# A change to a kernel

A Trainium2 kernel in raw Bass. Each change is traced through the code before it is run; then its result is given, and at the end why.

## The inputs

From the reference program:

~~~python
kernel_name = 'mk_decoder_preln_d2_seqx_r8_7ea5e7'
~~~

The reference program's inputs, by name, type and shape:

~~~text
x: float32 [32, 128, 128]
ctx_1024: float32 [32, 128, 128]
mask_1x1xSxS2_fk0: float32 [1, 1, 128, 128]
L0_attn_w_qkv: float32 [384, 128]
L0_attn_w_out: float32 [128, 128]
L0_xattn_Wo: float32 [128, 128]
L0_ffn_gate_kernel: float32 [128, 16]
L0_ffn_gate_bias: float32 [16]
L0_ffn_w_gate: float32 [16, 128, 64]
L0_ffn_w_up: float32 [16, 128, 64]
L0_ffn_w_down: float32 [16, 64, 128]
L0_ffn_sw_gate: float32 [128, 128]
L0_ffn_sw_up: float32 [128, 128]
L0_ffn_sw_down: float32 [128, 128]
L1_attn_Wq: float32 [128, 128]
L1_attn_Wk: float32 [128, 128]
L1_attn_Wv: float32 [128, 128]
L1_attn_Wo: float32 [128, 128]
L1_xattn_Wq: float32 [128, 128]
L1_xattn_Wk: float32 [128, 128]
L1_xattn_Wv: float32 [128, 128]
L1_xattn_Wo: float32 [128, 128]
L1_xattn_bo: float32 [128]
L1_ffn_gate: float32 [128, 8]
L1_ffn_experts_w1: float32 [8, 128, 512]
L1_ffn_experts_w2: float32 [8, 512, 128]
L1_ffn_experts_w3: float32 [8, 128, 512]
~~~

## The kernel

This version passes the check below. Parts that the changes do not touch are left out, as marked.

~~~python
from contextlib import ExitStack
import numpy as np
import concourse.bass as bass
from concourse import mybir
F32 = mybir.dt.float32
BF16 = mybir.dt.bfloat16
I32 = mybir.dt.int32
ALU = mybir.AluOpType
ACT = mybir.ActivationFunctionType
AX = mybir.AxisListType
B, S, D = 32, 128, 128
H, HD = 16, 8
GB = 4
# ... lines 14 to 19 stand in the diff
MASKED = -1e9
SLOTS = 6
STACK = SLOTS * HD
ONE_SIDE = (0, 0, 0, 1, 1, 2)
OTHER_SIDE = (0, 1, 2, 0, 1, 0)
PAIRS = H // 2
LN_EPS = 1e-5
DEN_EPS = 1e-8
E1, M1 = 16, 64
E2, M2 = 8, 512
C1 = E1 * M1 // 128
KEEP2 = 2
TOKENS = B * S
ROW = D + 2
DEST, WEIGHT = D, D + 1
REGION = TOKENS + S
TILES = TOKENS * KEEP2 // S + E2
GROUP_SENT = 16 * GB * KEEP2
QT = 4
TABLE_STEPS = 17
FAR = 65536.0
W1_LOADS = 21
SELF, CROSS, MOE, LINEAR, MASKX, ROUTE, ADD = range(7)
CHUNKS = {MOE: C1 + 1}
ATTN = (SELF, CROSS, LINEAR, MASKX)
STARTS = {"xupd": 1}
PARTS_AT = {
    SELF:   {0: (0, 1), 1: (2,), 2: (3,), 5: (5,)},
    CROSS:  {0: (0,), 1: (1,)},
    LINEAR: {0: (0, 1), 1: (2,), 2: (3,), 3: (4,), 5: (5,)},
    MASKX:  {0: (0,), 1: (1,), 2: (2,), 3: (3,), 5: (5,)},
}
PER_GROUP = {
# ... lines 53 to 59 left out
    "xTe":    (1, 0, 1, 1, 1, 1, 0),
    "ctx":    (0, 16, 0, 0, 16, 0, 0),
    "cT":     (0, 1, 0, 0, 1, 0, 0),
    "cTe":    (0, 0, 0, 0, 1, 0, 0),
    "q":      (1, 0, 0, 1, 1, 0, 0),
    "qe":     (1, 1, 0, 1, 1, 0, 0),
    "qf":     (0, 0, 0, 1, 0, 0, 0),
    "qr":     (1, 1, 0, 1, 1, 0, 0),
    "qp":     (2, 2, 0, 2, 2, 0, 0),
    "qst":    (96, 96, 0, 96, 96, 0, 0),
    "k":      (1, 0, 0, 1, 1, 0, 0),
    "ke":     (1, 1, 0, 1, 1, 0, 0),
    "kf":     (0, 0, 0, 1, 0, 0, 0),
    "kr":     (1, 1, 0, 1, 1, 0, 0),
    "kp":     (2, 2, 0, 2, 2, 0, 0),
    "kst":    (96, 96, 0, 96, 96, 0, 0),
    "phi":    (0, 0, 0, 4, 0, 0, 0),
    "v":      (1, 0, 0, 1, 1, 0, 0),
    "ve":     (1, 1, 0, 1, 1, 0, 0),
    "spread": (64, 64, 0, 64, 64, 0, 0),
# ... lines 80 to 87 stand in the diff
    "pv":     (UN, UN, 0, UN, UN, 0, 0),
    "ot":     (GB, GB, 0, GB, GB, 0, 0),
    "oq":     (GB, GB, 0, GB, GB, 0, 0),
    "den":    (0, 0, 0, GB, 0, 0, 0),
    "rden":   (GB, GB, 0, GB, GB, 0, 0),
    "on":     (GB, GB, 0, GB, GB, 0, 0),
    "oT":     (1, 1, 0, 1, 1, 0, 0),
    "oTe":    (1, 1, 0, 1, 1, 0, 0),
    "y":      (1, 1, 0, 1, 1, 0, 0),
    "bias":   (0, 0, 0, 0, 1, 0, 0),
    "lg":     (0, 0, 1, 0, 0, 1, 0),
    "lge":    (0, 0, 0, 0, 0, 1, 0),
    "route":  (0, 0, 25, 0, 0, 18, 0),
    "rexp":   (0, 0, 1, 0, 0, 1, 0),
    "comb":   (0, 0, 1, 0, 0, 0, 0),
    "combT":  (0, 0, 1, 0, 0, 0, 0),
    "combTe": (0, 0, 1, 0, 0, 0, 0),
    "pay":    (0, 0, 0, 0, 0, 2, 0),
    "payw":   (0, 0, 0, 0, 0, 1, 0),
# ... lines 107 to 109 left out
    "back":   (0, 0, 0, 0, 0, 0, 32),
# ... lines 111 to 120 left out
def decoder(nc, x, ctx, mask, w_qkv, w_out, x0_wo, gate1, bias1, w_gate1, w_up1, w_down1, s_gate1,
            s_up1, s_down1, l_wq, l_wk, l_wv, l_wo, m_wq, m_wk, m_wv, m_wo, m_bo, gate2, e_w1, e_w2,
            e_w3, ident, causal, tri, sel1, before_t, starts, steps, dests, padding, out):
    with ExitStack() as stack:
        def sb(name, shape, dt=F32):
            return stack.enter_context(nc.sbuf_tensor(name, shape, dt))
        def ps(name, shape, dt=F32):
            return stack.enter_context(nc.psum_tensor(name, shape, dt))
        def semaphore(name):
            return stack.enter_context(nc.semaphore("s_" + name))
# ... lines 131 to 139 left out
        s_cT = semaphore("cT")
        s_cTe = semaphore("cTe")
        s_q = semaphore("q")
        s_qe = semaphore("qe")
        s_qf = semaphore("qf")
        s_qr = semaphore("qr")
        s_qp = semaphore("qp")
        s_qst = semaphore("qst")
        s_k = semaphore("k")
        s_ke = semaphore("ke")
        s_kf = semaphore("kf")
        s_kr = semaphore("kr")
        s_kp = semaphore("kp")
        s_kst = semaphore("kst")
        s_phi = semaphore("phi")
        s_v = semaphore("v")
        s_ve = semaphore("ve")
        s_spread = semaphore("spread")
        s_s = semaphore("s")
# ... lines 159 to 165 stand in the diff
        s_pv = semaphore("pv")
        s_ot = semaphore("ot")
        s_oq = semaphore("oq")
        s_den = semaphore("den")
        s_rden = semaphore("rden")
        s_on = semaphore("on")
        s_oT = semaphore("oT")
        s_oTe = semaphore("oTe")
        s_y = semaphore("y")
        s_bias = semaphore("bias")
        s_lg = semaphore("lg")
        s_lge = semaphore("lge")
        s_route = semaphore("route")
        s_rexp = semaphore("rexp")
        s_comb = semaphore("comb")
        s_combT = semaphore("combT")
        s_combTe = semaphore("combTe")
        s_gate = semaphore("gate")
        s_up = semaphore("up")
# ... lines 185 to 196 left out
        s_back = semaphore("back")
# ... lines 198 to 212 left out
        def at(name, st, g, k):
            rate = PER_GROUP[name]
            value = STARTS.get(name, 0) + NG * sum(rate[:st]) + rate[st] * g + k
            return max(value, 0) if isinstance(value, int) else value
# ... lines 217 to 231 left out
        score = ps("score", [128, 2, UW])
        turned = ps("turned", [128, UW])
        front = ps("front", [128, GT])
        back = ps("back", [128, GT])
# ... lines 236 to 252 left out
        T = work[:, 0:4 * UW].rearrange("p (r c) -> p r c", r=4)
        PT = work[:, 4 * UW:6 * UW].rearrange("p (r c) -> p r c", r=2)
        OT = work[:, 6 * UW:7 * UW].rearrange("p (r c) -> p r c", r=2)
        O = work[:, 7 * UW:8 * UW].rearrange("p (r b c) -> p r b c", r=2, b=GB)
        OdT = work[:, 8 * UW:9 * UW].rearrange("p (r c) -> p r c", r=2)
        sg = work[:, 0:GT * 2].rearrange("p (r c) -> p r c", r=2)
        gu = work[:, GT * 2:GT * 4].rearrange("p (r c) -> p r c", r=2)
        hid = work[:, GT * 4:GT * 6].rearrange("p (r c) -> p r c", r=2)
        wide = work[:, GT * 6:GT * 10]
        wraw = sb("wraw", [128, 9, D])
        wT = sb("wT", [128, 9, D])
        wm = sb("wm", [128, 4, D])
        bo = sb("bo", [128, D])
        mneg = sb("mneg", [128, D])
        cm = sb("cm", [128, D])
        idf = sb("idf", [128, 128])
        idb = sb("idb", [128, 128], BF16)
        tr = sb("tr", [128, 16, 16])
        stats = sb("stats", [128, GB, 6])
        mv = sb("mv", [128, 2, GB, 2])
        veps = sb("veps", [128, GB])
# ... lines 274 to 280 stand in the diff
        gw = {MOE: sb("gw1", [128, E1]), ROUTE: sb("gw2", [128, E2])}
        earlier = sb("earlier", [128, 2, 128], BF16)
        start_r = sb("start_r", [128, E2])
        base = sb("base", [128, E2])
        step_r = sb("step_r", [128, 32 + TILES])
        dest = sb("dest", [128, B, KEEP2])
        chosen = sb("chosen", [128, 2, GB * E2], BF16)
        indexf = sb("indexf", [128, GB, KEEP2])
        index = sb("index", [128, 2, GB, KEEP2], I32)
        yindex = sb("yindex", [128, QT], I32)
        tl = sb("tl", [1, 8, TILES])
        table = sb("table", [1, 2 * TILES + E2], I32)
        bias_r = sb("bias_r", [128, E1])
        wg1 = sb("wg1", [128, E1 * M1 + 128])
        wu1 = sb("wu1", [128, E1 * M1 + 128])
        wd1 = sb("wd1", [128, C1 + 1, D])
        wg2 = heavy[:, 0:WE]
        wu2 = heavy[:, WE:2 * WE]
        wd2 = heavy[:, 2 * WE:3 * WE]
# ... lines 300 to 345 left out
        def _(sp):
# ... lines 347 to 355 left out
            sp.dma_start(bo[:, :], m_bo.rearrange("(a d) -> a d", a=1).broadcast_to([128, D])).then_inc(s_w1, 16)
            sp.dma_start(mneg[:, :], mask[0, 0]).then_inc(s_w1, 16)
            sp.dma_start(cm[:, :], causal).then_inc(s_w1, 16)
            sp.dma_start(tr[:, :, :], tri.rearrange("(a j) i -> a j i", a=1).broadcast_to([128, 16, 16])).then_inc(s_w1, 16)
            sp.dma_start(gw[MOE][:, :], gate1).then_inc(s_w1, 16)
            sp.dma_start(gw[ROUTE][:, :], gate2).then_inc(s_w1, 16)
            sp.dma_start(start_r[:, :], starts.rearrange("(a e) -> a e", a=1).broadcast_to([128, E2])).then_inc(s_w1, 16)
            sp.dma_start(base[:, :], starts.rearrange("(a e) -> a e", a=1).broadcast_to([128, E2])).then_inc(s_w1, 16)
            sp.dma_start(step_r[:, :], steps.rearrange("(a e) -> a e", a=1).broadcast_to([128, 32 + TILES])).then_inc(s_w1, 16)
            sp.dma_start(dest[:, :, :], dests).then_inc(s_w1, 16)
            sp.dma_start(routed[E2 * REGION:, :], padding[E2 * S:, :]).then_inc(s_pad, 16)
            sp.dma_start(bias_r[:, :], bias1.rearrange("(a d) -> a d", a=1).broadcast_to([128, E1])).then_inc(s_w1, 16)
# ... lines 368 to 373 left out
            def context(st, g, p):
                sp.wait_ge(s_cT, at("cT", st, g - 1, 0))
                settle(sp, "sp")
                if st == CROSS:
# ... lines 378 to 383 left out
            def slots(st, op, part):
                side = ONE_SIDE if op == (QRY if st == LINEAR else KEY) else OTHER_SIDE
                to = staged[op].rearrange("(h s d) t -> s h d t", s=SLOTS, d=HD)
                return [(to[i], parts[:, op, part, :]) for i in range(SLOTS) if side[i] == part]
            def stack_up(st, op, p):
                rows = staged[op].rearrange("(a i r) t -> i r a t", i=2, r=STACK)
                if op == (QRY if st == LINEAR else KEY):
# ... lines 391 to 430 left out
            def spreading(st, g, p):
                if st == CROSS:
# ... lines 433 to 438 left out
            for st in ATTN:
                if st in (CROSS, MASKX):
                    context(st, 0, 0)
                spreading(st, 0, 0)
                def body(g, p, first, last):
                    if not last:
                        if st in (CROSS, MASKX):
# ... lines 446 to 448 left out
            sp.wait_ge(s_s, at("s", MASKX, NG, 0))
# ... lines 450 to 469 left out
            def bring(g, p):
                sp.wait_ge(s_xupd, at("xupd", ADD, g - 1, 0))
                settle(sp, "sp")
                sp.wait_ge(s_back, at("back", ADD, g, 0))
# ... lines 474 to 490 left out
        def _(pool):
# ... lines 492 to 502 left out
            def values(st, g, p):
                pool.wait_ge(s_ctx, at("ctx", st, g, 16))
                pool.wait_ge(s_pv, at("pv", st, g - 1, 0))
                settle(pool, "pool")
                pool.tensor_copy(V[:, p, :, :, 0:HD], crow[:, p, :, :].rearrange("p b (h d) -> p b h d", d=HD)).then_inc(s_ve, 1)
            def query_parts(st, g):
                pool.wait_ge(s_qr, at("qr", st, g, 1))
                pool.wait_ge(s_qst, at("qst", st, g, 0))
                settle(pool, "pool")
                pool.tensor_copy(parts[:, QRY, 1, :], rest[:, QRY, :]).then_inc(s_qp, 1)
                pool.wait_ge(s_qp, at("qp", st, g, 1))
                pool.tensor_tensor(parts[:, QRY, 2, :], rest[:, QRY, :], parts[:, QRY, 1, :], ALU.subtract).then_inc(s_qp, 1)
            def key_parts(st, g):
                pool.wait_ge(s_kr, at("kr", st, g, 1))
                pool.wait_ge(s_kst, at("kst", st, g, 0))
                settle(pool, "pool")
                pool.tensor_copy(parts[:, KEY, 1, :], rest[:, KEY, :]).then_inc(s_kp, 1)
                pool.wait_ge(s_kp, at("kp", st, g, 1))
                pool.tensor_tensor(parts[:, KEY, 2, :], rest[:, KEY, :], parts[:, KEY, 1, :], ALU.subtract).then_inc(s_kp, 1)
            def operand_parts(st, g):
                if st == CROSS:
                    key_parts(st, g)
                    query_parts(st, g)
# ... lines 526 to 531 stand in the diff
                pool.wait_ge(s_payw, at("payw", ROUTE, g, 1))
                settle(pool, "pool")
                pool.wait_ge(s_index, at("index", ROUTE, g, 1))
                settle(pool, "pool")
                for b in range(GB):
                    for c in range(KEEP2):
                        pool.indirect_dma_start(out=routed, out_offset=bass.IndirectOffsetOnAxis(ap=index[:, p, b, c:c + 1], axis=0),
                                                in_=pay[:, p, b, c, :], in_offset=None).then_inc(s_sent[p], 16)
            for st in range(ADD):
                rsqrt(st, 0, 0)
                if st in ATTN:
                    operand_parts(st, 0)
                if st == CROSS:
                    values(st, 0, 0)
# ... lines 546 to 555 stand in the diff
            def send(t, q, first, last):
                pool.wait_ge(s_yw, 2 * (t + 1))
                settle(pool, "pool")
                pool.indirect_dma_start(out=outputs, out_offset=bass.IndirectOffsetOnAxis(ap=yindex[:, q:q + 1], axis=0),
                                        in_=t_y[:, q, :], in_offset=None).then_inc(s_ysent[q], 16)
            tiles(pool, send)
        @block.scalar
        def _(act):
            for n in range(3):
                act.wait_ge(s_wT, n + 1)
                act.activation(wT[:, 3 * n:3 * n + 3, :], front[:, 0:3 * D].rearrange("p (a b) -> p a b", a=3), ACT.Copy).then_inc(s_wTe, 1)
            def features():
                act.activation(phi_e[:, :], front[:, :], ACT.Exp).then_inc(s_phi, 1)
                act.activation(phi_r[:, :], front[:, :], ACT.Relu).then_inc(s_phi, 1)
            def first_query_part(st, g, rows):
                act.wait_ge(s_qst, at("qst", st, g, 0))
                act.activation(parts[:, QRY, 0, :], rows, ACT.Copy).then_inc(s_qe, 1)
            def first_key_part(st, g, rows):
                act.wait_ge(s_kst, at("kst", st, g, 0))
                act.activation(parts[:, KEY, 0, :], rows, ACT.Copy).then_inc(s_ke, 1)
            def front_part(st, g, p, k):
                if k == 0 and st == MASKX:
                    act.wait_ge(s_cT, at("cT", st, g, 1))
                    act.activation(cT[:, p, :], front[:, :], ACT.Copy).then_inc(s_cTe, 1)
                if k == 0 and st == CROSS:
                    act.wait_ge(s_cT, at("cT", st, g, 1))
                    first_key_part(st, g, front[:, :])
                if k == 1:
                    act.wait_ge(s_xT, at("xT", st, g, 1))
                    if st == CROSS:
                        first_query_part(st, g, front[:, :])
                    else:
                        act.activation(xT[:, p, :], front[:, :], ACT.Copy).then_inc(s_xTe, 1)
                if k == 2 and st in (SELF, MASKX):
                    act.wait_ge(s_q, at("q", st, g, 1))
                    first_query_part(st, g, front[:, :])
                if k == 2 and st == LINEAR:
                    act.wait_ge(s_q, at("q", st, g, 1))
                    act.wait_ge(s_kf, at("kf", st, g, 0))
                    features()
                if k == 3 and st in (SELF, MASKX):
                    act.wait_ge(s_k, at("k", st, g, 1))
                    first_key_part(st, g, front[:, :])
                if k == 3 and st == LINEAR:
                    act.wait_ge(s_k, at("k", st, g, 1))
                    act.wait_ge(s_qf, at("qf", st, g, 1))
                    features()
                    first_query_part(st, g, src[:, p, :])
                if k == 4 and st == LINEAR:
                    act.wait_ge(s_kf, at("kf", st, g, 1))
                    first_key_part(st, g, dense[:, p, :])
# ... lines 607 to 624 stand in the diff
            def copy_out(st, g, b):
                act.wait_ge(s_pv, at("pv", st, g, 2 * b + 2))
                act.activation(OT[:, b % 2, :], back[:, :], ACT.Copy).then_inc(s_ot, 1)
            def slot(st, g, p, t, first, last, flush):
                if st != LINEAR:
                    if t >= 2:
                        if not flush:
# ... lines 632 to 642 stand in the diff
                    for k in PARTS_AT[st].get(t, ()):
                        front_part(st, g + 1, 1 - p, k)
                if t == 4 and not first:
                    act.wait_ge(s_oT, at("oT", st, g - 1, 1))
                    act.activation(OdT[:, 1 - p, :], front[:, :], ACT.Copy).then_inc(s_oTe, 1)
            def attention(st):
                for k in range(6):
                    front_part(st, 0, 0, k)
                def body(g, p, first, last):
                    for t in range(UN):
                        slot(st, g, p, t, first, last, False)
                groups(act, body)
                for t in range(5):
                    slot(st, NG, NG % 2, t, False, True, True)
            def experts(st):
                def routing(g, p, k):
                    if k == 0:
                        act.wait_ge(s_xT, at("xT", st, g, 1))
                        act.activation(xT[:, p, :], front[:, :], ACT.Copy).then_inc(s_xTe, 1)
                    if k == 1:
                        n = GB * NE[st]
                        act.wait_ge(s_lg, at("lg", st, g, 1))
                        act.activation(lr[:, 0, 0:n], front[:, 0:n], ACT.Exp, scale=-1.0).then_inc(s_rexp, 1)
# ... lines 666 to 671 left out
                def body(g, p, first, last):
                    for c in range(CHUNKS[st]):
# ... lines 674 to 678 left out
                        act.activation(sg[:, c % 2, :], score[:, 0, (c % 2) * GT:(c % 2 + 1) * GT], ACT.Silu).then_inc(s_silu, 1)
                groups(act, body)
            def route():
                st = ROUTE
                def fill(g, p):
# ... lines 684 to 686 left out
                    act.activation(pay[:, p, :, :, 0:D], xn[:, p, :, :].unsqueeze(2).broadcast_to([128, GB, KEEP2, D]), ACT.Copy).then_inc(s_pay, 1)
# ... lines 688 to 693 left out
                def body(g, p, first, last):
                    n = GB * E2
                    act.wait_ge(s_route, at("route", st, g, 2))
                    act.activation(lr[:, 3, 0:n], lr[:, 2, 0:n], ACT.Exp).then_inc(s_rexp, 1)
# ... lines 698 to 701 left out
            def routed_experts():
# ... lines 703 to 705 left out
                def body(t, q, first, last):
# ... lines 707 to 710 left out
                    act.activation(t_sg[:, p, :], score[:, 0, p * M2:(p + 1) * M2], ACT.Silu).then_inc(s_tsilu, 1)
# ... lines 712 to 715 left out
            attention(SELF)
            attention(CROSS)
            experts(MOE)
            attention(LINEAR)
            attention(MASKX)
# ... lines 721 to 723 left out
        def _(pe):
# ... lines 725 to 739 left out
            def front_free(st, g):
                if st != CROSS:
# ... lines 742 to 745 left out
            def front_part(st, g, p, k, tail):
                own = st in (SELF, LINEAR)
                if k == 0:
                    front_free(st, g)
                    if st in (CROSS, MASKX):
# ... lines 751 to 754 left out
                if k == 1:
                    if st == MASKX:
                        pe.wait_ge(s_cTe, at("cTe", st, g, 1))
                    if st == CROSS:
                        pe.wait_ge(s_kr, at("kr", st, g, 1))
                    transposed_x(st, g, p)
                if k == 2 and st != CROSS:
                    pe.wait_ge(s_xTe, at("xTe", st, g, 1))
                    w = {SELF: wT[:, WQ, :], LINEAR: wT[:, LQ, :], MASKX: wm[:, MQ, :]}[st]
                    pe.matmul(front[:, :], w, xT[:, p, :], start=True, stop=True).then_inc(s_q, 1)
                if k == 3 and st != CROSS:
                    if st == LINEAR:
                        pe.wait_ge(s_phi, at("phi", st, g, 2))
                    else:
                        pe.wait_ge(s_qr, at("qr", st, g, 1))
                    w = {SELF: wT[:, WK, :], LINEAR: wT[:, LK, :], MASKX: wm[:, MK, :]}[st]
                    pe.matmul(front[:, :], w, (xT if own else cT)[:, p, :], start=True, stop=True).then_inc(s_k, 1)
                if k == 5 and st != CROSS:
                    if st == LINEAR:
                        pe.wait_ge(s_phi, at("phi", st, g, 4))
                    else:
                        pe.wait_ge(s_kr, at("kr", st, g, 1))
                    if tail:
                        pe.wait_ge(s_oTe, at("oTe", st, g - 2, 1))
                    w = {SELF: wT[:, WV, :], LINEAR: wT[:, LV, :], MASKX: wm[:, MV, :]}[st]
                    for b in range(GB):
                        m = pe.matmul(front[:, b * D:(b + 1) * D], (xT if own else cT)[:, p, b * S:(b + 1) * S], w, start=True, stop=True)
                    m.then_inc(s_v, 1)
            def scores(st, g, p, t):
                if t == 0:
# ... lines 785 to 794 stand in the diff
                    a = UH // 2 * u + q
# ... lines 796 to 801 stand in the diff
                    m = pe.transpose(turned[:, h * S:(h + 1) * S], T[:, t % 4, h * S:(h + 1) * S], idf[:, :])
                m.then_inc(s_pt, 1)
            def weigh(st, g, p, t):
                b, u = t // 2, t % 2
                if st == LINEAR:
                    pe.wait_ge(s_t, at("t", st, g, t + 1))
                else:
                    pe.wait_ge(s_pte, at("pte", st, g, t + 1))
                if t == 0:
                    pe.wait_ge(s_ve, at("ve", st, g, 1))
                if u == 0:
                    pe.wait_ge(s_on, at("on", st, g, b))
                for i in range(UH):
                    h = UH * u + i
                    j, s = h % 4, h // 4
                    mov = T[:, t % 4, i * S:(i + 1) * S] if st == LINEAR else PT[:, t % 2, i * S:(i + 1) * S]
                    m = pe.matmul(back[32 * j:32 * j + HD + 1, s * S:(s + 1) * S], V[:, p, b, h, :], mov, start=True, stop=True)
                m.then_inc(s_pv, 1)
            def token_rows(st, g, b):
                pe.wait_ge(s_ot, at("ot", st, g, b + 1))
                for s in range(4):
                    m = pe.transpose(back[:, s * 128:(s + 1) * 128], OT[:, b % 2, s * S:(s + 1) * S], idf[:, :])
                m.then_inc(s_oq, 1)
            def out_rows(st, g, p, others):
                pe.wait_ge(s_on, at("on", st, g, GB))
                if others:
                    if st == CROSS:
                        pe.wait_ge(s_qr, at("qr", st, g + 2, 1))
                    elif st == LINEAR:
# ... lines 831 to 837 left out
            def project(st, g, p, others):
                pe.wait_ge(s_oTe, at("oTe", st, g, 1))
                if others and st != CROSS:
                    pe.wait_ge(s_ve, at("ve", st, g + 2, 1))
                w = {SELF: wT[:, WOUT, :], CROSS: wT[:, XWO, :], LINEAR: wT[:, LO, :], MASKX: wm[:, MO, :]}[st]
# ... lines 843 to 845 left out
            def slot(st, g, p, t, first, last, flush):
                if not flush:
                    scores(st, g, p, t)
                if t % 2 == 1:
                    if t >= 5 and not flush:
                        token_rows(st, g, (t - 5) // 2)
                    elif t < 5 and not first:
                        token_rows(st, g - 1, (t + UN - 5) // 2)
                if st != LINEAR:
                    if t >= 2:
                        if not flush:
                            turn(st, g, t - 2)
                    elif not first:
                        turn(st, g - 1, t + UN - 2)
                if not last and not flush:
# ... lines 861 to 866 left out
                if t >= 3:
                    if not flush:
                        weigh(st, g, p, t - 3)
                elif not first:
                    weigh(st, g - 1, 1 - p, t + UN - 3)
            def attention(st):
                if st > 0:
                    pe.wait_ge(s_xupd, at("xupd", st, 0, 0))
                if st == MASKX:
# ... lines 876 to 878 left out
                def body(g, p, first, last):
                    for t in range(UN):
# ... lines 881 to 884 left out
            def experts(st):
# ... lines 886 to 900 left out
                def chunk(g, p, c):
# ... lines 902 to 904 left out
                    pe.matmul(score[:, 0, (c % 2) * GT:(c % 2 + 1) * GT], wg1[:, cols], xT[:, p, :], start=True, stop=True).then_inc(s_gate, 1)
                    pe.wait_ge(s_gu, at("gu", st, pg, pc + 1))
                    pe.matmul(score[:, 1, (c % 2) * GT:(c % 2 + 1) * GT], wu1[:, cols], xT[:, p, :], start=True, stop=True).then_inc(s_up, 1)
# ... lines 908 to 912 left out
                def down(g, c):
# ... lines 914 to 921 left out
                    for b in range(GB):
                        m = pe.matmul(back[:, b * D:(b + 1) * D], rows[:, c % 2, b * S:(b + 1) * S], wd1[:, c, :],
# ... lines 924 to 942 left out
            def route():
                st = ROUTE
                def logits(g, p):
                    pe.wait_ge(s_xTe, at("xTe", st, g, 1))
                    for b in range(GB):
                        m = pe.matmul(back[:, b * E2:(b + 1) * E2], xT[:, p, b * S:(b + 1) * S], gw[st][:, :], start=True, stop=True)
                    m.then_inc(s_lg, 1)
                def places(g, p):
                    pe.wait_ge(s_chosen, at("chosen", st, g, 1))
                    ch = chosen[:, p, :].rearrange("p (b e) -> p b e", b=GB)
                    for b in range(GB + 1):
                        if b < GB:
                            m = pe.matmul(score[:, 0, b * E2:(b + 1) * E2], earlier[:, 0, :], ch[:, b, :], start=True, stop=(b == 0))
                        for a in range(b):
                            m = pe.matmul(score[:, 0, b * E2:(b + 1) * E2], earlier[:, 1, :], ch[:, a, :], start=(b == GB and a == 0), stop=(a == b - 1))
# ... lines 958 to 966 left out
            def routed_experts():
# ... lines 968 to 979 left out
                def down(t, p, col):
# ... lines 981 to 983 left out
                    for c in range(M2 // 128):
                        m = pe.matmul(back[:, 0:D], t_hT[:, p, c * 128:(c + 1) * 128], wd2[:, bass.ds(col + c * D, D)],
# ... lines 986 to 992 left out
                def body(t, q, first, last):
# ... lines 994 to 998 left out
                    pe.matmul(score[:, 0, p * M2:(p + 1) * M2], xT[:, p, 0:S], wg2[:, bass.ds(col, M2)], start=True, stop=True).then_inc(s_tg, 1)
# ... lines 1000 to 1005 left out
                    pe.matmul(score[:, 1, p * M2:(p + 1) * M2], xT[:, p, 0:S], wu2[:, bass.ds(col, M2)], start=True, stop=True).then_inc(s_tu, 1)
# ... lines 1007 to 1011 left out
            attention(SELF)
            attention(CROSS)
            experts(MOE)
            attention(LINEAR)
            attention(MASKX)
# ... lines 1017 to 1019 left out
        def _(dve):
            dve.memset(heavy[:, 0:2 * WE], 0.0).then_inc(s_zero, 1)
            dve.memset(back[:, :], 0.0).then_inc(s_zero, 1)
# ... lines 1023 to 1026 left out
            def statistics(st, g, p):
                if st > SELF:
# ... lines 1029 to 1039 left out
                dve.tensor_scalar(veps[:, :], mv[:, p, :, 1], LN_EPS, None, ALU.add).then_inc(s_veps, 1)
            def normalise(st, g, p):
                dve.wait_ge(s_rstd, at("rstd", st, g, 1))
                xg = rows(g)
                for b in range(GB):
                    dve.tensor_scalar(xn[:, p, b, :], xg[:, b, :], mv[:, p, b, 0:1], rstd[:, p, b:b + 1], ALU.subtract, ALU.mult).then_inc(s_xn, 1)
# ... lines 1046 to 1053 left out
            def front_part(st, g, p, k):
                if k == 0 and st == CROSS:
                    key_rest(st, g, front[:, :])
                if k == 1 and st == CROSS:
                    query_rest(st, g, front[:, :])
                if k == 2 and st in (SELF, MASKX):
                    query_rest(st, g, front[:, :])
                if k == 3 and st in (SELF, MASKX):
                    key_rest(st, g, front[:, :])
                if k == 2 and st == LINEAR:
                    dve.wait_ge(s_phi, at("phi", st, g, 2))
                    dve.scalar_tensor_tensor(src[:, p, :], phi_e[:, :], 1.0, phi_r[:, :], ALU.min, ALU.add).then_inc(s_qf, 1)
                if k == 3 and st == LINEAR:
                    dve.wait_ge(s_phi, at("phi", st, g, 4))
                    dve.scalar_tensor_tensor(dense[:, p, :], phi_e[:, :], 1.0, phi_r[:, :], ALU.min, ALU.add).then_inc(s_kf, 1)
                    query_rest(st, g, src[:, p, :])
                if k == 4 and st == LINEAR:
                    key_rest(st, g, dense[:, p, :])
            def scores(st, g, t, between):
                dve.wait_ge(s_s, at("s", st, g, t + 1))
                sv = score[:, t % 2, :].rearrange("p (h k) -> p h k", h=UH)
                tv = T[:, t % 4, :].rearrange("p (h k) -> p h k", h=UH)
                nm = negm[:, t % 2, :]
                if st == LINEAR:
                    dve.tensor_tensor(tv, sv, cm[:, :].unsqueeze(1).broadcast_to([128, UH, S]), ALU.mult).then_inc(s_t, 1)
                    between()
                elif st == MASKX:
# ... lines 1081 to 1097 stand in the diff
                d = ov[:, :, HD]
                if st == LINEAR:
                    dve.tensor_scalar(den[:, :], d, DEN_EPS, None, ALU.add).then_inc(s_den, 1)
                    dve.wait_ge(s_den, at("den", st, g, b + 1))
                    d = den[:, :]
                dve.reciprocal(rden[:, :], d).then_inc(s_rden, 1)
                dve.wait_ge(s_rden, at("rden", st, g, b + 1))
                dve.tensor_tensor(O[:, p, b, :].rearrange("p (h d) -> p h d", d=HD), ov[:, :, 0:HD],
                                  rden[:, :].unsqueeze(2).broadcast_to([128, H, HD]), ALU.mult).then_inc(s_on, 1)
            def residual(st, g):
                xg = rows(g)
                if st == MASKX:
                    dve.tensor_tensor(xg, xg, bo[:, :].unsqueeze(1).broadcast_to([128, GB, D]), ALU.add).then_inc(s_bias, 1)
                    dve.wait_ge(s_bias, at("bias", st, g, 1))
                dve.wait_ge(s_y, at("y", st, g, 1))
                dve.tensor_tensor(xg, front[:, :].rearrange("p (b d) -> p b d", b=GB), xg, ALU.add).then_inc(s_xupd, 1)
            def slot(st, g, p, t, first, last, flush):
                def between():
                    if t == 0 and not flush and not last:
                        normalise(st, g + 1, 1 - p)
                    if t % 2 == 1:
                        if t >= 5 and not flush:
                            divide(st, g, p, (t - 5) // 2)
                        elif t < 5 and not first:
                            divide(st, g - 1, 1 - p, (t + UN - 5) // 2)
# ... lines 1123 to 1133 stand in the diff
                    if t == 0 and not last:
                        statistics(st, g + 1, 1 - p)
                    scores(st, g, t, between)
                if t == 6 and not first:
                    residual(st, g - 1)
            def attention(st):
                if st == MASKX:
                    dve.tensor_scalar(mneg[:, :], mneg[:, :], -1.0, 1.0, ALU.mult, ALU.add).then_inc(s_mneg, 1)
                    dve.wait_ge(s_mneg, 1)
                    dve.tensor_scalar(mneg[:, :], mneg[:, :], MASKED, None, ALU.mult).then_inc(s_mneg, 1)
                    dve.wait_ge(s_mneg, 2)
                statistics(st, 0, 0)
                normalise(st, 0, 0)
                for k in range(5):
                    front_part(st, 0, 0, k)
                if st == SELF:
                    dve.wait_ge(s_x1, 16)
                def body(g, p, first, last):
                    for t in range(UN):
                        slot(st, g, p, t, first, last, False)
# ... lines 1154 to 1156 left out
            def ranks(st, g, k, val, m, out_i):
# ... lines 1158 to 1165 left out
                comp = v3.unsqueeze(2).broadcast_to(shape)
                cand = v3.unsqueeze(3).broadcast_to(shape)
                av = a.rearrange("p (b j i) -> p b j i", b=GB, j=m)
                bv = bq.rearrange("p (b j i) -> p b j i", b=GB, j=m)
                left = tr[:, 0:m, 0:m].unsqueeze(1).broadcast_to(shape)
                dve.tensor_tensor(av, comp, cand, ALU.is_equal).then_inc(s_route, 1)
                step(g, k + 2, dve.tensor_tensor(bv, comp, cand, ALU.is_gt))
                step(g, k + 3, dve.tensor_tensor(av, av, left, ALU.mult))
                step(g, k + 4, dve.tensor_tensor(a, a, bq, ALU.add))
                step(g, k + 5, dve.tensor_reduce(lr[:, out_i, 0:GB * m], a.rearrange("p (c i) -> p c i", i=m), AX.X, ALU.add))
                step(g, k + 6, dve.tensor_scalar(lr[:, out_i, 0:GB * m], lr[:, out_i, 0:GB * m], float(keep), None, ALU.is_lt))
            def experts(st):
# ... lines 1178 to 1194 left out
                def route_moe(g, k):
                    if k == 0:
                        dve.wait_ge(s_rexp, at("rexp", st, g, 1))
                        step(g, 1, dve.tensor_scalar(small(1), small(0), 1.0, None, ALU.add))
                        step(g, 2, dve.reciprocal(small(2), small(1)))
                        step(g, 3, dve.tensor_tensor(by_row(small(3)), by_row(small(2)), bias_r[:, :].unsqueeze(1).broadcast_to([128, GB, E1]), ALU.add))
                        a = small(3).rearrange("p (c i) -> p c i", i=4)
                        pr = wide[:, 0:6 * 16].rearrange("p (c i) -> p c i", i=6)
                        dve.tensor_tensor(pr[:, :, 0:3], a[:, :, 0:3], a[:, :, 1:4], ALU.add).then_inc(s_route, 1)
                        dve.tensor_tensor(pr[:, :, 3:5], a[:, :, 0:2], a[:, :, 2:4], ALU.add).then_inc(s_route, 1)
                        step(g, 6, dve.tensor_tensor(pr[:, :, 5:6], a[:, :, 0:1], a[:, :, 3:4], ALU.add))
                        step(g, 7, dve.tensor_reduce(lr[:, 4, 0:16], pr, AX.X, ALU.max))
                    if k == 1:
                        ranks(st, g, 7, lr[:, 4, 0:16], 4, 5)
                        step(g, 14, dve.tensor_tensor(small(6).rearrange("p (c i) -> p c i", i=4), small(3).rearrange("p (c i) -> p c i", i=4),
                                                      lr[:, 5, 0:16].unsqueeze(2).broadcast_to([128, 16, 4]), ALU.mult))
                    if k == 2:
                        ranks(st, g, 14, small(6), 16, 7)
                    if k == 3:
                        step(g, 21, dve.tensor_tensor(small(8), small(6), small(7), ALU.mult))
                        weights(g, 21, 2.5, 1e-20)
                def weights(g, k, scale, eps):
                    dve.tensor_reduce(lr[:, 9, 0:GB], by_row(small(8)), AX.X, ALU.add).then_inc(s_wsum, 1)
                    dve.wait_ge(s_wsum, at("wsum", st, g, 1))
                    dve.tensor_scalar(lr[:, 10, 0:GB], lr[:, 9, 0:GB], eps, None, ALU.add).then_inc(s_wsum, 1)
# ... lines 1220 to 1222 left out
                    dve.tensor_tensor(by_row(small(13)), by_row(small(8)), lr[:, 11, 0:GB].unsqueeze(2).broadcast_to([128, GB, ne]), ALU.mult).then_inc(s_wsum, 1)
                    dve.wait_ge(s_wsum, at("wsum", st, g, 4))
                    dve.tensor_scalar(small(8), small(13), scale, None, ALU.mult).then_inc(s_wsum, 1)
# ... lines 1226 to 1238 left out
                def chunk(g, c):
# ... lines 1240 to 1242 left out
                    dve.tensor_tensor(gu[:, b, :], score[:, 1, b * GT:(b + 1) * GT], sg[:, b, :], ALU.mult).then_inc(s_gu, 1)
                    if c < C1:
                        dve.wait_ge(s_cw, at("cw", st, g, c + 1))
                        dve.wait_ge(s_gu, at("gu", st, g, c + 1))
                        dve.tensor_tensor(hid[:, b, :], turned[:, b * GT:(b + 1) * GT], gu[:, b, :], ALU.mult).then_inc(s_h, 1)
# ... lines 1248 to 1254 left out
                def added(g):
                    xg = rows(g)
                    dve.wait_ge(s_down, at("down", st, g, n))
                    dve.tensor_tensor(xg, back[:, :].rearrange("p (b d) -> p b d", b=GB), xg, ALU.add).then_inc(s_xupd, 1)
                groups(dve, body)
                added(NG - 1)
            def route():
# ... lines 1262 to 1273 left out
                def body(g, p, first, last):
# ... lines 1275 to 1277 left out
                    dve.tensor_copy(small(0), back[:, 0:w]).then_inc(s_lge, 1)
                    dve.wait_ge(s_lge, at("lge", st, g, 1))
                    step(g, 1, dve.tensor_reduce(lr[:, 1, 0:GB], by_row(small(0)), AX.X, ALU.max))
                    step(g, 2, dve.tensor_tensor(by_row(small(2)), by_row(small(0)), lr[:, 1, 0:GB].unsqueeze(2).broadcast_to([128, GB, E2]), ALU.subtract))
# ... lines 1282 to 1286 left out
                    step(g, 9, dve.tensor_tensor(small(8), small(3), small(7), ALU.mult))
                    dve.tensor_reduce(lr[:, 9, 0:GB], by_row(small(8)), AX.X, ALU.add).then_inc(s_wsum, 1)
# ... lines 1289 to 1291 left out
                    dve.tensor_tensor(by_row(small(13)), by_row(small(8)), lr[:, 10, 0:GB].unsqueeze(2).broadcast_to([128, GB, E2]), ALU.mult).then_inc(s_wsum, 1)
                    dve.wait_ge(s_wsum, at("wsum", st, g, 3))
                    dve.wait_ge(s_place, at("place", st, g, 1))
                    step(g, 10, dve.tensor_tensor(by_row(small(4)), by_row(score[:, 0, 0:w]), base[:, :].unsqueeze(1).broadcast_to([128, GB, E2]), ALU.add))
                    step(g, 11, dve.tensor_tensor(base[:, :], score[:, 0, w:w + E2], base[:, :], ALU.add))
                    step(g, 12, dve.tensor_tensor(small(5), small(4), small(7), ALU.mult))
                    step(g, 13, dve.tensor_reduce(indexf[:, :, 1], by_row(small(5)), AX.X, ALU.max))
                    step(g, 14, dve.scalar_tensor_tensor(small(6), small(7), -FAR, small(4), ALU.mult, ALU.add))
                    step(g, 15, dve.tensor_reduce(lr[:, 11, 0:GB], by_row(small(6)), AX.X, ALU.min))
                    step(g, 16, dve.tensor_scalar(indexf[:, :, 0], lr[:, 11, 0:GB], FAR, None, ALU.add))
                    both = wide[:, 0:KEEP2 * w].rearrange("p (b c e) -> p b c e", b=GB, c=KEEP2)
                    shape = [128, GB, KEEP2, E2]
                    step(g, 17, dve.tensor_tensor(both, by_row(small(5)).unsqueeze(2).broadcast_to(shape), indexf[:, :, :].unsqueeze(3).broadcast_to(shape), ALU.is_equal))
                    step(g, 18, dve.tensor_tensor(both, both, by_row(small(13)).unsqueeze(2).broadcast_to(shape), ALU.mult))
                    if not isinstance(g, int) or g >= 2:
                        dve.wait_ge(s_sent[p], sent_before(g, p))
                    dve.tensor_reduce(pay[:, p, :, :, WEIGHT], both, AX.X, ALU.add).then_inc(s_payw, 1)
                    dve.tensor_copy(index[:, p, :, :], indexf[:, :, :]).then_inc(s_index, 1)
                groups(dve, body)
            def tabulate():
# ... lines 1312 to 1320 left out
                step(2, dve.tensor_tensor(over, tokens.unsqueeze(2).broadcast_to([1, E2, 32]), step_r[0:1, 0:32].unsqueeze(1).broadcast_to([1, E2, 32]), ALU.is_gt))
                step(3, dve.tensor_reduce(full, over, AX.X, ALU.add))
                square = wide[0:1, 0:E2 * E2].rearrange("p (e k) -> p e k", e=E2)
                step(4, dve.tensor_tensor(square, tr[0:1, 0:E2, 0:E2], full.unsqueeze(1).broadcast_to([1, E2, E2]), ALU.mult))
                step(5, dve.tensor_reduce(cover, square, AX.X, ALU.add))
                step(6, dve.tensor_tensor(end, cover, full, ALU.add))
                step(7, dve.tensor_scalar(end, end, float(S), None, ALU.mult))
# ... lines 1328 to 1330 left out
                step(8, dve.tensor_tensor(past, nth.unsqueeze(2).broadcast_to(shape), end.unsqueeze(1).broadcast_to(shape), ALU.is_ge))
                step(9, dve.tensor_reduce(expert, past, AX.X, ALU.add))
                step(10, dve.tensor_tensor(past, past, full.unsqueeze(1).broadcast_to(shape), ALU.mult))
                step(11, dve.tensor_reduce(skipped, past, AX.X, ALU.add))
                step(12, dve.scalar_tensor_tensor(row, skipped, -float(S), nth, ALU.mult, ALU.add))
                step(13, dve.scalar_tensor_tensor(row, expert, float(REGION), row, ALU.mult, ALU.add))
                step(14, dve.tensor_scalar(col, expert, float(E2 - 1), float(M2), ALU.min, ALU.mult))
# ... lines 1338 to 1340 left out
            def routed_experts():
# ... lines 1342 to 1344 left out
                def weighted(t, q):
# ... lines 1346 to 1348 left out
                    dve.tensor_scalar(t_y[:, q, :], back[:, 0:D], t_rows[:, q, WEIGHT:WEIGHT + 1], None, ALU.mult).then_inc(s_yw, 1)
                    dve.tensor_copy(yindex[:, q:q + 1], t_rows[:, q, DEST:DEST + 1]).then_inc(s_yw, 1)
                copy_rows(0, 0)
                def body(t, q, first, last):
# ... lines 1353 to 1361 left out
                    dve.tensor_tensor(t_hid[:, p, :], score[:, 1, p * M2:(p + 1) * M2], t_sg[:, p, :], ALU.mult).then_inc(s_thid, 1)
# ... lines 1363 to 1366 left out
            def add():
                def body(g, p, first, last):
                    xg = rows(g)
                    dve.wait_ge(s_back, at("back", ADD, g, 32))
                    dve.tensor_tensor(xg, y_first[:, p, :, :], xg, ALU.add).then_inc(s_half, 1)
                    dve.wait_ge(s_half, at("half", ADD, g, 1))
                    dve.tensor_tensor(xg, y_second[:, p, :, :], xg, ALU.add).then_inc(s_xupd, 1)
                groups(dve, body)
            attention(SELF)
            attention(CROSS)
            experts(MOE)
            attention(LINEAR)
            attention(MASKX)
# ... lines 1380 to 1382 left out
            add()
# ... lines 1384 to 1419 left out
~~~

## The check

Each version is built for the chip and then run in the instruction-level simulator with its race detector on. The run must end, and the outputs must be finite and agree with the reference within bounds. A version can fail by a data race, a semaphore race, a deadlock, NaN or inf, wrong values, a read of memory that it has not written, or a refusal by the build. The simulator fills memory that was never written with NaN and refuses most reads of bytes that still belong to an earlier tile. The race detector takes semaphore waits and drains, with what follows from them, as order. Queue order serves between TensorE's matmuls and transposes, except in the row-tile case below; on another engine it does not order a compute instruction's write after an earlier compute instruction's read, whatever the distance. It also counts as data races, when nothing orders them, two engines on one PSUM bank and 32-partition quadrant, reads included; two matmuls from different row tiles of one tiling mode into one bank and quadrant; and two Pool instructions in which different Q7 cores both read or both write the same 16 partitions, the cores being counted from each operand's start partition. A wait on an engine's compute instruction covers its earlier compute instructions. Most reads of SBUF or PSUM bytes last written under another tensor's name are refused, padding included.

## Change 1, to the kernel above

~~~diff
--- before.py
+++ after.py
@@ -14,6 +14,7 @@
 NG = B // GB
 GT = GB * S
 UH = 8
+UE = {0: UH, 1: UH, 4: 6}
 UN = GB * H // UH
 UW = UH * S
 SCALE = float(1.0 / np.sqrt(np.float32(HD)))
@@ -80,8 +81,8 @@
     "s":      (UN, UN, 0, UN, UN, 0, 0),
     "sm":     (0, 0, 0, 0, UN, 0, 0),
     "negm":   (UN, UN, 0, 0, UN, 0, 0),
-    "t":      (0, 0, 0, UN, 0, 0, 0),
-    "shift":  (UN, UN, 0, 0, 0, 0, 0),
+    "t":      (UN, UN, 0, UN, UN, 0, 0),
+    "eb":     (0, 0, 0, 0, UN, 0, 0),
     "e":      (UN, UN, 0, 0, UN, 0, 0),
     "pt":     (UN, UN, 0, 0, UN, 0, 0),
     "pte":    (UN, UN, 0, 0, UN, 0, 0),
@@ -159,7 +160,7 @@
         s_sm = semaphore("sm")
         s_negm = semaphore("negm")
         s_t = semaphore("t")
-        s_shift = semaphore("shift")
+        s_eb = semaphore("eb")
         s_e = semaphore("e")
         s_pt = semaphore("pt")
         s_pte = semaphore("pte")
@@ -274,7 +275,6 @@
         half = sb("half", [128, GB])
         rstd = sb("rstd", [128, 2, GB])
         negm = sb("negm", [128, 2, UH])
-        shifts = sb("shifts", [128, 2, UH])
         den = sb("den", [128, H])
         rden = sb("rden", [128, H])
         sel = sb("sel1s", [128, C1, 128], BF16)
@@ -526,6 +526,11 @@
                 else:
                     query_parts(st, g)
                     key_parts(st, g)
+            def shift(st, g, t):
+                pool.wait_ge(s_negm, at("negm", st, g, t + 1))
+                n = UE[st]
+                tv = T[:, t % 4, 0:n * S].rearrange("p (h k) -> p h k", h=n)
+                pool.tensor_tensor(tv, tv, negm[:, t % 2, 0:n].unsqueeze(2).broadcast_to([128, n, S]), ALU.add).then_inc(s_t, 1)
             def scatter(g, p):
                 pool.wait_ge(s_pay, at("pay", ROUTE, g, 2))
                 settle(pool, "pool")
@@ -546,10 +551,17 @@
                 def body(g, p, first, last):
                     if not last:
                         rsqrt(st, g + 1, 1 - p)
-                        if st in ATTN:
+                        if st in (SELF, CROSS, LINEAR):
                             operand_parts(st, g + 1)
                         if st == CROSS:
                             values(st, g + 1, 1 - p)
+                    if st == MASKX:
+                        for t in range(UN):
+                            shift(st, g, t)
+                            if t == 2 and not last:
+                                query_parts(st, g + 1)
+                            if t == 4 and not last:
+                                key_parts(st, g + 1)
                     if st == ROUTE:
                         scatter(g, p)
                 groups(pool, body)
@@ -607,18 +619,16 @@
                 if k == 5 and st != CROSS:
                     act.wait_ge(s_v, at("v", st, g, 1))
                     act.activation(V[:, p, :, :, 0:HD], front[:, :].rearrange("p (b h d) -> p b h d", b=GB, d=HD), ACT.Copy).then_inc(s_ve, 1)
+            def shifted_exponential(st, g, t):
+                act.wait_ge(s_negm, at("negm", st, g, t + 1))
+                for i in range(UE[st], UH):
+                    tv = T[:, t % 4, i * S:(i + 1) * S]
+                    m = act.activation(tv, tv, ACT.Exp, bias=negm[:, t % 2, i:i + 1])
+                m.then_inc(s_eb, 1)
             def exponential(st, g, t):
-                if st == MASKX:
-                    act.wait_ge(s_negm, at("negm", st, g, t + 1))
-                    for i in range(UH):
-                        tv = T[:, t % 4, i * S:(i + 1) * S]
-                        m = act.activation(tv, tv, ACT.Exp, bias=negm[:, t % 2, i:i + 1])
-                else:
-                    act.wait_ge(s_shift, at("shift", st, g, t + 1))
-                    for i in range(UH):
-                        m = act.activation(T[:, t % 4, i * S:(i + 1) * S], score[:, t % 2, i * S:(i + 1) * S], ACT.Exp,
-                                           bias=shifts[:, t % 2, i:i + 1], scale=SCALE)
-                m.then_inc(s_e, 1)
+                act.wait_ge(s_t, at("t", st, g, t + 1))
+                tv = T[:, t % 4, 0:UE[st] * S]
+                act.activation(tv, tv, ACT.Exp, scale=1.0 if st == MASKX else SCALE).then_inc(s_e, 1)
             def copy_turned(st, g, t):
                 act.wait_ge(s_pt, at("pt", st, g, t + 1))
                 act.activation(PT[:, t % 2, :], turned[:, :], ACT.Copy).then_inc(s_pte, 1)
@@ -632,11 +642,13 @@
                             copy_turned(st, g, t - 2)
                     elif not first:
                         copy_turned(st, g - 1, t + UN - 2)
-                if t % 2 == 0 and st in (LINEAR, MASKX):
+                if t % 2 == 0:
                     if t >= 4 and not flush:
                         copy_out(st, g, (t - 4) // 2)
                     elif t < 4 and not first:
                         copy_out(st, g - 1, (t + UN - 4) // 2)
+                if st == MASKX and not flush:
+                    shifted_exponential(st, g, t)
                 if st != LINEAR and not flush:
                     exponential(st, g, t)
                 if not last and not flush:
@@ -785,10 +797,8 @@
                     pe.wait_ge(s_spread, at("spread", st, g, 64))
                 if st == MASKX:
                     pe.wait_ge(s_sm, at("sm", st, g, t - 1))
-                elif st == LINEAR:
+                else:
                     pe.wait_ge(s_t, at("t", st, g, t - 1))
-                else:
-                    pe.wait_ge(s_e, at("e", st, g, t - 1))
                 b, u = t // 2, t % 2
                 cols = slice(b * S, (b + 1) * S)
                 for q in range(UH // 2):
@@ -796,6 +806,8 @@
                     m = pe.matmul(score[:, t % 2, q * 2 * S:(q + 1) * 2 * S], stacked[:, p, a, cols], spread[:, p, a, :, cols], start=True, stop=True)
                 m.then_inc(s_s, 1)
             def turn(st, g, t):
+                if st == MASKX:
+                    pe.wait_ge(s_eb, at("eb", st, g, t + 1))
                 pe.wait_ge(s_e, at("e", st, g, t + 1))
                 pe.wait_ge(s_pte, at("pte", st, g, t))
                 for h in range(UH):
@@ -1081,17 +1093,14 @@
                     dve.scalar_tensor_tensor(tv, sv, SCALE, mneg[:, :].unsqueeze(1).broadcast_to([128, UH, S]), ALU.mult, ALU.add).then_inc(s_sm, 1)
                     between()
                     dve.wait_ge(s_sm, at("sm", st, g, t + 1))
-                    dve.wait_ge(s_e, at("e", st, g, t - 1))
+                    dve.wait_ge(s_t, at("t", st, g, t - 1))
+                    dve.wait_ge(s_eb, at("eb", st, g, t - 1))
                     dve.tensor_reduce(nm, tv, AX.X, ALU.max, negate=True).then_inc(s_negm, 1)
                 else:
                     dve.tensor_reduce(nm, sv, AX.X, ALU.max, negate=True).then_inc(s_negm, 1)
-                    dve.wait_ge(s_e, at("e", st, g, t - 1))
+                    between()
                     dve.wait_ge(s_negm, at("negm", st, g, t + 1))
-                    dve.tensor_scalar(shifts[:, t % 2, :], nm, SCALE, None, ALU.mult).then_inc(s_shift, 1)
-                    between()
-            def copy_out(st, g, b):
-                dve.wait_ge(s_pv, at("pv", st, g, 2 * b + 2))
-                dve.tensor_copy(OT[:, b % 2, :], back[:, :]).then_inc(s_ot, 1)
+                    dve.tensor_tensor(tv, sv, nm.unsqueeze(2).broadcast_to([128, UH, S]), ALU.add).then_inc(s_t, 1)
             def divide(st, g, p, b):
                 dve.wait_ge(s_oq, at("oq", st, g, b + 1))
                 ov = back[:, :].rearrange("p (h r) -> p h r", h=H)
@@ -1123,11 +1132,6 @@
                     if t > 0 and not flush and not last:
                         for k in PARTS_AT[st].get(t - 1, ()):
                             front_part(st, g + 1, 1 - p, k)
-                    if t % 2 == 0 and st in (SELF, CROSS):
-                        if t >= 4 and not flush:
-                            copy_out(st, g, (t - 4) // 2)
-                        elif t < 4 and not first:
-                            copy_out(st, g - 1, (t + UN - 4) // 2)
                 if flush:
                     between()
                 else:
~~~

### Trace

1. Hunks in diff order.
- `UE` maps stages 0, 1, 4 to 8, 8, 6 heads.
- `PER_GROUP`: `t` now also counts for SELF, CROSS and MASKX, `eb` is new, `shift` goes.
- `s_shift` becomes `s_eb`; buffer `shifts` goes.
- Pool gains `shift`, an in-place add on `T[:, t % 4, 0:768]` with `negm`, counted on `s_t`.
- Pool's body moves the MASKX operand parts in among the shifts.
- ACT: `shifted_exponential` (heads 6 and 7, `s_eb`) and a wide in-place `exponential` (`s_e`).
- ACT's slot: `copy_out` in all attention stages.
- PE: `scores` waits `s_t` in all stages but MASKX; `turn` also waits `s_eb` in MASKX.
- DVE: `scores` writes `T` in SELF and CROSS; `copy_out` goes.

2. Constants. SELF, CROSS, MASKX are 0, 1, 4, so each `UE[st]` lookup made is present; LINEAR never calls `exponential` or `shift`. `UN` = 4·16/8 = 8, `UW` = 1024, `NG` = 8. The totals of `s_t` are 64 after SELF, 128 after CROSS, 192 after LINEAR. DVE makes one increment per unit in SELF, CROSS and LINEAR, Pool one in MASKX. Table and code agree.

3. Can two engines' increments of `s_t` meet one wait? Pool's first MASKX increment follows `pool.wait_ge(s_negm, at("negm", st, g, t + 1))`. DVE raises that after all its LINEAR increments. No DVE increment follows in MASKX, so count 193 belongs to Pool alone.

4. SELF and CROSS score reuse. `score[:, t % 2]` is two 2 KiB banks. PE unit t waits `at("t", st, g, t - 1)`: at t=2, count 1, so unit 0's add is done; at t=7, count 6, unit 5. The add is DVE's last read of that half, after the reduce. ACT no longer reads score. At CROSS t=0 the count is 63, SELF's unit 6 of the last group, same half. PE and DVE are kept off one bank.

5. Does DVE overwrite `T[:, t % 4]` too early? It waits `s_s` at t+1. PE's slot order is scores, token rows, turn(t-2), weigh(t-3). Scores(4) follows turn(0), issued in slot 2, and turn(0) waited `s_e` for exp(0). One wait on scores(4) covers those TensorE instructions. At t=0 of a later group, turn(g-1, 4) ran in slot 6. The write is ordered after every reader and after ACT's write.

6. `negm` in SELF and CROSS is written and read by DVE, where queue order does not protect a write after a read. For t=2, add(0) raises `s_t` to 1, PE scores(2) waits for 1, and DVE waits `s_s` 3 before reducing again. That closes the loop. The add reads `nm` after `s_negm` t+1, which satisfies the Trainium skill's VectorE page: DRAIN does not make a same-engine read safe.

7. MASKX ownership of T. DVE writes all heads, waits `s_sm`, reduces, raises `s_negm`. Pool then adds heads 0–5 and ACT exponentiates heads 6–7: columns 0–767 and 768–1023, disjoint. ACT's wide exponential waits `s_t` t+1. PE's turn waits both `s_eb` and `s_e`, hence all eight heads. A DVE rewrite four units later is covered by `s_s` as in step 5.

8. Reuse of `negm` in MASKX. Before reducing into half t % 2, DVE waits `s_t` and `s_eb` at t-1: for t=2 both hold unit 0, so Pool's and ACT's reads are over. At g=0, t=0 the wait values are 191 and 0, already met.

9. Legality. Pool's operands `T` and `negm` are fp32 SBUF views; PSUM is not touched. Each Q7 core serves its own 16 partitions, and all operands start at partition 0, so no two cores cross. DVE's add has one PSUM input, `sv`, and one SBUF input; the Trainium skill's PSUM page allows one tensor input from PSUM. `exponential` reads and writes the same elements with an immediate scale.

10. Pool's `shift` omits `settle`. Its body is left out, so its purpose is not established here; the printed `wait_ge` gives the data order, and `query_parts` has a second instruction guarded by a bare wait. A residual risk only.

11. Pool deadlock in MASKX? After shift(2), `query_parts` waits `s_qr` of g+1. DVE does `query_rest` in slot 3 inside `between()`, before `negm` of unit 3. It needs ACT's part k=2, in ACT slot 2 after exponential(2), which needs only shift(2). DVE's later wait for `s_t` in slot 3 asks for units 0 and 1. Pool proceeds to shift(3), ACT slot 3 to part k=3, DVE slot 4 to `key_rest`, then `negm`(4). shift(4) and `key_parts` follow. No cycle. The `rsqrt` before shift(0) depends on statistics issued before scores(0), and `normalise` waits for it in that slot. On the last group the parts are skipped.

12. Does moving `between()` ahead of the add block SELF or CROSS? In CROSS slot 1, DVE's `key_rest` of g+1 needs ACT slot 0 after exponential(0), hence `s_t` of unit 0, already made. `divide` for b=2 of g-1 needs token rows in PE slot 1, which need `copy_out` in ACT slot 0, before exponential(0). In slot 5, `divide(0)` needs ACT's slot-4 copy, again ahead of exponential(4). Nothing in `between()` at t needs exp(t).

13. ACT `copy_out` in SELF. At t=4 it waits `s_pv` 2, weigh(1), which PE issues in slot 4 after turn(2). turn(2) needs exp(2), and weigh(1) needs copy_turned(1), ACT slot 3; neither needs exp(4). At t=0 it copies b=2 after weigh(5) of g-1, at t=2 b=3. During flush t=0 and t=2 copy b=2 and 3, and t=4 copies nothing, so four `s_ot` per group as tabled.

14. Its memory. At the first copy, the rows of `back` that weigh does not write come from DVE's memset; PE's weigh follows DVE's `s_t` through ACT, so `s_pv` carries the memset to ACT. Token rows wait `s_ot` before writing `back`, `divide` waits `s_oq`, the next even weigh waits `s_on`: one engine on that bank at a time. `OT[:, b % 2]` was read by token_rows(b-2), earlier on PE than the weigh awaited. Closed.

15. Values. SELF: exp(SCALE·(s − max)), the old formula factored. MASKX: T is already scaled and masked, scale 1.0, with max subtracted by Pool or by the bias. Both are at most exp(0) and feed the unchanged division.

16. Weighing. No fault emerged. The riskiest new access is Pool's in-place add on T between DVE's write and ACT's exponential; `pool.wait_ge(s_negm, ...)` and `act.wait_ge(s_t, at("t", st, g, t + 1))` close it. Unprinted helpers, `settle` chiefly, leave some doubt. The forecast is a pass.

Verdict before the run: it passes the check (chance of passing: 84 in 100).

### Result

The version passed the check.

## Why change 1 passed

A near version failed with a data race:

~~~text
PsumBankConflict: PSUM bank conflict (core 0): Activation READ(score) and the earlier DVE READ(score) both use PSUM bank 1, partitions 0-31, and nothing orders them: the earlier instruction is DVE instruction #33 and engine Activation is only synchronized with DVE instructions through #28.
Prior Instruction I-9853 : DVE TensorTensor out=[dt.float32@work_set:[[9216, 128], [1, 768]]] in=[dt.float32@score_set:[[2048, 128], [1, 768]], dt.float32@negm_set:[[16, 128], [1, 6], [0, 128]]] op=AluOpType.add  update:S[s_t]++1
[cut]
~~~

From that version to this one (the hunks that bear on the fault; 6 others are left out):

~~~diff
--- before.py
+++ after.py
@@ -15,5 +15,5 @@
 GT = GB * S
 UH = 8
-UE = 6
+UE = {0: UH, 1: UH, 4: 6}
 UN = GB * H // UH
 UW = UH * S
@@ -623,18 +621,12 @@
                     act.activation(V[:, p, :, :, 0:HD], front[:, :].rearrange("p (b h d) -> p b h d", b=GB, d=HD), ACT.Copy).then_inc(s_ve, 1)
             def shifted_exponential(st, g, t):
-                if st == MASKX:
-                    act.wait_ge(s_negm, at("negm", st, g, t + 1))
-                else:
-                    act.wait_ge(s_shift, at("shift", st, g, t + 1))
-                for i in range(UE, UH):
+                act.wait_ge(s_negm, at("negm", st, g, t + 1))
+                for i in range(UE[st], UH):
                     tv = T[:, t % 4, i * S:(i + 1) * S]
-                    if st == MASKX:
-                        m = act.activation(tv, tv, ACT.Exp, bias=negm[:, t % 2, i:i + 1])
-                    else:
-                        m = act.activation(tv, score[:, t % 2, i * S:(i + 1) * S], ACT.Exp, bias=shifts[:, t % 2, i:i + 1], scale=SCALE)
+                    m = act.activation(tv, tv, ACT.Exp, bias=negm[:, t % 2, i:i + 1])
                 m.then_inc(s_eb, 1)
             def exponential(st, g, t):
                 act.wait_ge(s_t, at("t", st, g, t + 1))
-                tv = T[:, t % 4, 0:UE * S]
+                tv = T[:, t % 4, 0:UE[st] * S]
                 act.activation(tv, tv, ACT.Exp, scale=1.0 if st == MASKX else SCALE).then_inc(s_e, 1)
             def copy_turned(st, g, t):
@@ -645,6 +637,4 @@
                 act.activation(OT[:, b % 2, :], back[:, :], ACT.Copy).then_inc(s_ot, 1)
             def slot(st, g, p, t, first, last, flush):
-                if st in (SELF, CROSS) and not flush:
-                    shifted_exponential(st, g, t)
                 if st != LINEAR:
                     if t >= 2:
@@ -1110,9 +1099,7 @@
                 else:
                     dve.tensor_reduce(nm, sv, AX.X, ALU.max, negate=True).then_inc(s_negm, 1)
-                    dve.wait_ge(s_eb, at("eb", st, g, t - 1))
+                    between()
                     dve.wait_ge(s_negm, at("negm", st, g, t + 1))
-                    dve.tensor_scalar(shifts[:, t % 2, UE:UH], nm[:, UE:UH], SCALE, None, ALU.mult).then_inc(s_shift, 1)
-                    between()
-                    dve.tensor_tensor(tv[:, 0:UE, :], sv[:, 0:UE, :], nm[:, 0:UE].unsqueeze(2).broadcast_to([128, UE, S]), ALU.add).then_inc(s_t, 1)
+                    dve.tensor_tensor(tv, sv, nm.unsqueeze(2).broadcast_to([128, UH, S]), ALU.add).then_inc(s_t, 1)
             def divide(st, g, p, b):
                 dve.wait_ge(s_oq, at("oq", st, g, b + 1))
~~~

`score` is `[128, 2, UW]` fp32 with `UW` = 1024, so each half fills two 2 KiB banks. Columns 512 to 1023 of a half share its second bank.

In SELF and CROSS one engine now reads that half: DVE reduces it, then runs `dve.tensor_tensor(tv, sv, nm.unsqueeze(2).broadcast_to([128, UH, S]), ALU.add).then_inc(s_t, 1)` over all eight heads. ACT works on `T` after `act.wait_ge(s_t, at("t", st, g, t + 1))`. PE rewrites the half only after `pe.wait_ge(s_t, at("t", st, g, t - 1))`.

The near version split the heads at `UE = 6`. DVE added heads 0 to 5 (the message's `[1, 768]`), while ACT read heads 6 and 7 straight from `score[:, t % 2, i * S:(i + 1) * S]`. Columns 512 to 767 and columns 768 to 1023 lie in one bank, the message's bank 1. ACT waited only for `s_shift`, which DVE raised before that add, so ACT was ordered through #28 (likely the `shifts` instruction) but not #33.

The deciding rule is the PSUM page's, and the message applies it: two engines on one bank and quadrant collide, even both reading disjoint columns. MASKX keeps its split because there the heads are divided in SBUF.

On a chip. No chip run of this version is shown, and a pass in the simulator leaves that open.

The trace in hindsight. The forecast was right. Step 4 decided it: "ACT no longer reads score", with the reuse wait recounted as count 1 at t=2 (unit 0) and 6 at t=7 (unit 5). Step 7 supports it, since MASKX's split at column 768 is in `T`, not PSUM.

Recounting gives the same 64, 128 and 192 for `s_t`, and 191 and 0 for the first MASKX waits.

Step 10 rested on the left-out body of `settle`. The run settles that its absence in `shift` breaks nothing in the check. Step 11 leaned on left-out lines for what `query_rest` and `rsqrt` wait for; the run ended, so no cycle exists there. Step 16 ranked Pool's add on `T` as riskiest; the near run shows the bank sharing in `score` as a closer danger.

To carry over. When a PSUM tile's columns are split between VectorE and ScalarE, convert the split to 2 KiB banks; if both engines touch one bank and quadrant, reads included, a semaphore must order them, or one engine should take the tile to SBUF first.
